# A change to a kernel

A Trainium2 kernel in raw Bass. Each change is traced through the code before it is run; then its result is given, and at the end why.

## The inputs

From the reference program:

~~~python
kernel_name = 'mk_gnn_resnorm_d1_gnn_r8_da2d11'
~~~

The reference program's inputs, by name, type and shape:

~~~text
x: float32 [6250, 128]
src: int32 [100000]
dst: int32 [100000]
L0_gnn_W_msg_1: float32 [128, 128]
L0_gnn_b_msg_1: float32 [128]
L0_gnn_W_msg_2: float32 [128, 128]
L0_gnn_b_msg_2: float32 [128]
L0_gnn_W_msg_3: float32 [128, 128]
L0_gnn_b_msg_3: float32 [128]
L0_gnn_W_att_1: float32 [256, 1]
L0_gnn_b_att_1: float32 [1]
L0_gnn_W_att_2: float32 [256, 1]
L0_gnn_b_att_2: float32 [1]
L0_gnn_W_att_3: float32 [256, 1]
L0_gnn_b_att_3: float32 [1]
L0_gnn_W_c1: float32 [256, 128]
L0_gnn_b_c1: float32 [128]
L0_gnn_W_c2: float32 [128, 128]
L0_gnn_b_c2: float32 [128]
~~~

## The kernel

This version passes the check below. Parts that the changes do not touch are left out, as marked.

~~~python
import itertools
import math
import numpy as np
import concourse.bass as bass
import concourse.mybir as mybir
from contextlib import ExitStack
P = 128
HEADS = 3
WIN = 48
TILES = 2
GROUP = TILES * P
ROW = P + HEADS
CHUNK = 4
COLS = CHUNK * P
UNIT = 8
DONE = float(1 << 20)
FAR = 64.0
BEYOND = 4096.0
PARTS = 3 * HEADS
CELL = 32
SUMS_AT = 64
FLT_MAX = 3.4028234663852886e38
EPS = 1e-5
DOWN = 2.0 ** 64
HOT = 3
HOT_GROUPS = 94
HOT_WIDTHS = (6, 9, 10)
PAIRS = 4
RING = 8
TWO, THREE = 2, 3
AHEAD = 3
NEAR = 6
HOTS = 4
Q_RING = 6
REGS = 16
class Straight:
    def __init__(self, nc):
        self.nc = nc
    def __enter__(self):
        return self
    def __exit__(self, *_):
        return False
    def sync(self, program):
        program(self.nc.sync)
    def scalar(self, program):
        program(self.nc.scalar)
    def vector(self, program):
        program(self.nc.vector)
    def gpsimd(self, program):
        program(self.nc.gpsimd)
    def tensor(self, program):
        program(self.nc.tensor)
def gnn_program(nc, x, x_t, src, dst, w_first, w_rest, b_rows, table, hot_table, near_table, q_table, out, n_edges):
    f32, bf16, i32 = mybir.dt.float32, mybir.dt.bfloat16, mybir.dt.int32
    ALU, ACT, AX = mybir.AluOpType, mybir.ActivationFunctionType, mybir.AxisListType.X
    n_nodes = x.shape[0]
    n_blocks = -(-n_nodes // P)
    n_cols = n_blocks * P
    n_pad = -(-max(n_cols, n_nodes + WIN) // 32) * 32
    n_chunks = -(-n_blocks // CHUNK)
    n_groups = -(-n_edges // GROUP)
    n_rows = -(-n_groups // P)
    full_groups = n_edges // GROUP
    tail_edges = n_edges - full_groups * GROUP
    pair = CHUNK // TILES
    n_hot = HOT_GROUPS
    hot_nodes = HOT * P
    assert n_hot <= min(P, full_groups) and n_hot % pair == 0
    f16, u16 = mybir.dt.float16, mybir.dt.uint16
    assert WIN <= P
    def blocks_of(c):
        return min(CHUNK, n_blocks - c * CHUNK)
    def width_of(g):
        if g < n_hot:
            return HOT_WIDTHS[g // CELL]
        share = min(1.0, (g // CELL + 1) * CELL / n_groups)
        mean = 2 * GROUP * n_nodes / n_edges * share
        return min(WIN, 4 * -(-int(mean + 12 * share + 2 + 3.99) // 4))
    COUNT_STEPS = -(-n_hot // PAIRS)
    HOT_AT = COUNT_STEPS + 2
    LONG = COUNT_STEPS
# ... lines 82 to 87 left out
    again_order = [tuple(range(g, min(g + pair, n_groups))) for g in range(0, n_groups, pair)]
    columns_most = max(len(u) * TILES * width_of(g) for u in first_order + again_order for g in u)
    assert (HEADS + 1) * columns_most <= 512 * TILES
    def nodes_of(c):
        return min(COLS, n_nodes - c * COLS)
    def block_nodes(i):
        return min(P, n_nodes - i * P)
    def tile_edges(g, h):
        return min(P, n_edges - g * GROUP - h * P)
    ctx = ExitStack()
    with ctx:
        def sb(name, shape, dt=f32):
            return ctx.enter_context(nc.sbuf_tensor(name, shape, dt))
        def sem(name):
            return ctx.enter_context(nc.semaphore(name))
        counts_flat = sb("counts", [P, hot_nodes * n_blocks], u16)
        counts = counts_flat[:, :].rearrange("p (b d) -> p b d", b=n_blocks)
        logits_or_x = sb("logits_or_x", [P, max(HEADS * hot_nodes, TWO * COLS)])
        hot_ld = logits_or_x[:, 0:HEADS * hot_nodes].rearrange("p (k d) -> p k d", k=HEADS)
        x_cols = logits_or_x[:, 0:TWO * COLS].rearrange("p (j n) -> p j n", j=TWO)
        cap = sb("cap", [P, n_rows])
        acc = sb("acc", [P, HEADS + 1, n_pad])
        sums_all = acc[SUMS_AT:SUMS_AT + HEADS + 1, HEADS, :]
        n_win = -(-n_groups // REGS) * REGS
        upper_words = n_win + (1 + HOTS) * COLS // 2 + Q_RING * UNIT // TILES * PARTS // 2
        side = sb("side", [P, max(NEAR * COLS // 2, upper_words)])
        near = side[0:WIN, 0:NEAR * COLS // 2].bitcast(bf16)
        win_row = side[SUMS_AT:SUMS_AT + 1, 0:n_win].bitcast(i32)
        assert WIN <= SUMS_AT and n_groups <= n_win <= n_rows * P
        rest_w = sb("rest_w", [P, 4 * P + 2 * HEADS + 1])
        w3, wc2 = rest_w[:, 0:P], rest_w[:, 3 * P:4 * P]
# ... lines 119 to 124 left out
        columns = sb("columns", [P, WIN])
        hot_cols = max(HOT_WIDTHS) * n_blocks
        columns_i = counts_flat[:, :].bitcast(i32)[:, 0:hot_cols]
        per_node = sb("per_node", [P, n_blocks, HEADS])
# ... lines 129 to 132 left out
        down_col = sb("down_col", [P, 1])
        refine = sb("refine", [P, CHUNK])
        less_col = sb("less_col", [P, 1])
        less_col_i = sb("less_col_i", [P, 1], i32)
        n_hot_w = HEADS * hot_nodes
        FIN = max(6 * COLS, THREE * n_hot_w)
        fin = sb("fin", [P, FIN])
        x_fin = fin[:, 0:2 * COLS].rearrange("p (j i f) -> p j i f", j=2, f=P)
        y_fin = fin[:, 2 * COLS:4 * COLS].rearrange("p (j i f) -> p j i f", j=2, f=P)
        v_fin = fin[:, 4 * COLS:5 * COLS].rearrange("p (i f) -> p i f", f=P)
        hidden = fin[:, 5 * COLS:6 * COLS]
        node_sums = sb("node_sums", [P, 2, CHUNK, HEADS + 1])
        scale = sb("scale", [P, 2, CHUNK, HEADS])
        stats = sb("stats", [P, 2, CHUNK, 6])
        moments = sb("moments", [P, 2, CHUNK, 2])
        spread = sb("spread", [P, 2, CHUNK])
        n_ids = n_rows * GROUP
        assert n_ids <= 4 * COLS
        HOT_RING = PAIRS * TILES
        n_lo, n_comb = HOT_RING * P // 2, HOT_RING * hot_cols // 2
        hot_lo = fin[:, 0:n_lo].bitcast(bf16).rearrange("p (j c) -> p j c", c=P)
        hot_comb = fin[:, n_lo:n_lo + n_comb].bitcast(bf16).rearrange("p (j c) -> p j c", c=hot_cols)
        at_index = n_lo + n_comb
        lo_t = fin[:, at_index:at_index + n_hot * TILES].rearrange("p (g h) -> p g h", h=TILES)
        at_index += n_hot * TILES
        comb_t = fin[:, at_index:at_index + n_hot * TILES].rearrange("p (g h) -> p g h", h=TILES)
        at_index += n_hot * TILES
        assert at_index >= n_ids
        iota16 = fin[:, at_index:at_index + hot_cols // 2].bitcast(f16)
        assert hot_cols % 2 == 0
        at_index += hot_cols // 2
        tally_sum = fin[:, at_index:at_index + max(HOT_WIDTHS)]
        at_index += max(HOT_WIDTHS)
        same = fin[:, at_index:at_index + GROUP // 2].bitcast(bf16)
        assert at_index + GROUP // 2 <= FIN
        hot_wt = fin[:, 0:THREE * n_hot_w].rearrange("p (j k d) -> p j k d", j=THREE, k=HEADS)
        hot_logit = sb("hot_logit", [P, TWO, hot_nodes])
        n_out = HOT * HEADS * (P + 1)
        assert n_out <= FIN - 2 * 2 * COLS
        hot_out = fin[:, FIN - n_out:FIN].rearrange("p (h k f) -> p h k f", h=HOT, k=HEADS)
        ids_i = fin[:, 0:n_ids].bitcast(i32).rearrange("p (r e) -> p r e", e=GROUP)
        dst_left = sb("dst_left", [P, n_rows, GROUP])
        src_t = sb("src_t", [P, TILES, n_groups], i32)
        dst_t = sb("dst_t", [P, n_groups, TILES], bf16)
        win_col = sb("win_col", [P, n_rows])
        wide = sb("wide", [P, n_rows])
        least = sb("least", [P, 1])
        least_all = sb("least_all", [1, 1])
        late = sb("late", [1, 1])
        more = sb("more", [1, 1], i32)
        WORK = 7536
        work = sb("work", [P, WORK])
        def area(at, *dims):
            n = 1
            for d in dims:
                n *= d
            view = work[:, at:at + n]
            if len(dims) == 2:
                view = view.rearrange("p (a b) -> p a b", a=dims[0])
            if len(dims) == 3:
                view = view.rearrange("p (a b c) -> p a b c", a=dims[0], b=dims[1])
            if len(dims) == 4:
                view = view.rearrange("p (a b c d) -> p a b c d", a=dims[0], b=dims[1], c=dims[2])
            return view, at + n
        bank = [ctx.enter_context(nc.psum_tensor(f"bank{i}", [P, 512], f32)) for i in range(8)]
        h1, at = area(0, 2, COLS)
        h2, at = area(at, 2, COLS)
        rows, at = area(at, THREE, CHUNK, ROW)
        T_RING = 5
        x_ring, at = area(at, T_RING, COLS)
        first_w, at = area(at, 2 * P + 2)
        w1, w2 = first_w[:, 0:P], first_w[:, P:2 * P]
        b1, b2 = first_w[:, 2 * P:2 * P + 1], first_w[:, 2 * P + 1:2 * P + 2]
        part_rest, at = area(at, n_blocks, HEADS)
        assert at <= WORK
        L1_BANKS, L2_BANKS, L3_BANK, LOGIT_BANK = (0, 1), (2, 5), 3, 6
        assert n_hot <= P < n_groups
        acc_flat = acc[:, :, :].rearrange("p k n -> p (k n)")
        n_zeros = HEADS * n_pad
        by_pool = 9 * n_zeros // 19
        by_act = -(-(n_zeros - by_pool) // n_chunks)
        COUNT_PIECES = 20
        piece = -(-(hot_nodes * n_blocks // 2) // COUNT_PIECES)
        zeroed = 1 + COUNT_PIECES + len(range(0, n_pad, piece)) + n_chunks
        s_wa = sem("s_wa")
        s_wu = sem("s_wu")
        s_x = [sem(f"s_x{c}") for c in range(n_chunks)]
        s_src = sem("s_src")
        s_ids = sem("s_ids")
        s_const = sem("s_const")
        s_cdve = sem("s_cdve")
        s_l1 = sem("s_l1")
        s_h1 = sem("s_h1")
        s_l2 = sem("s_l2")
        s_h2 = sem("s_h2")
        s_l3 = sem("s_l3")
        s_msg = sem("s_msg")
        s_pq = sem("s_pq")
        s_row = sem("s_row")
        s_tab = [sem(f"s_tab{j}") for j in range(THREE)]
        s_split = sem("s_split")
        s_zero = sem("s_zero")
        s_qt = sem("s_qt")
        s_dst = sem("s_dst")
        s_counts = sem("s_counts")
        SPLIT_STEPS = 5
        def split_parts(dve, chain, blocks):
            value = per_node[:, blocks, 0:HEADS]
            for j in range(3):
                part = parts[:, blocks, j * HEADS:(j + 1) * HEADS]
                chain(dve.tensor_copy(part, value))
                if j < 2:
                    chain(dve.tensor_tensor(part_rest[:, blocks, :], value, part, ALU.subtract))
                    value = part_rest[:, blocks, :]
        def chained(eng, s):
            count = [0]
            def chain(instruction):
                count[0] += 1
                instruction.then_inc(s, 1)
                eng.wait_ge(s, count[0])
            return chain
        def column(v):
            return v.rearrange("(p o) -> p o", o=1)
        with Straight(nc) as block:
            @block.sync
            def _(sp):
                def load_x(c):
                    n = nodes_of(c)
                    if c >= T_RING:
                        sp.wait_ge(s_l3, c - T_RING + 1)
                    sp.dma_start(x_ring[:, c % T_RING, 0:n], x_t[:, c * COLS:c * COLS + n]).then_inc(s_x[c], 16)
                def store_rows(c):
                    n = nodes_of(c)
                    sp.wait_ge(s_row, c + 1)
                    if n == COLS:
                        to = table[c * COLS:(c + 1) * COLS, :].rearrange("(i p) f -> p i f", p=P)
                        of = rows[:, c % THREE, :, :]
                    else:
                        to, of = table[c * COLS:n_nodes, :], rows[0:n, c % THREE, 0, :]
                    sp.dma_start(to, of).then_inc(s_tab[c % THREE], 16)
                def store_parts():
                    by_lane = q_table.rearrange("(p i) q -> p i q", i=n_blocks + 1)
                    sp.wait_ge(s_split, SPLIT_STEPS * n_chunks)
                    sp.dma_start(by_lane[0:P, :, :], parts[:, :, :]).then_inc(s_qt, 16)
                    sp.dma_start(by_lane[P:P + WIN, 0:n_blocks, :], parts[0:WIN, 1:n_blocks + 1, :]).then_inc(s_qt, 16)
# ... lines 278 to 295 left out
            def _(act):
# ... lines 297 to 299 left out
                for s in range(n_chunks + 3):
                    if s < n_chunks:
# ... lines 302 to 308 left out
                        if c >= 2:
                            act.wait_ge(s_l2, c - 1)
                        act.activation(h1[:, c % 2, 0:n], bank[L1_BANKS[c % 2]][:, 0:n], ACT.Relu,
                                       bias=b1[:, 0:1]).then_inc(s_h1, 1)
                    if 0 <= s - 3 < n_chunks:
                        d = s - 3
                        nb, m = blocks_of(d), min(nodes_of(d), P)
                        act.wait_ge(s_msg, d + 1)
                        act.activation(rows[0:m, d % THREE, 0:nb, 0:P], rows[0:m, d % THREE, 0:nb, 0:P],
                                       ACT.Relu).then_inc(s_row, 1)
            @block.vector
            def _(dve):
# ... lines 321 to 328 left out
                dve.memset(down_col[:, :], -0.5 * math.log(DOWN))
                for g in range(0, n_rows * P, CELL):
                    of = slice(g % P, g % P + CELL), slice(g // P, g // P + 1)
                    colder = max(g, min(n_hot, g + CELL - 1))
                    dve.memset(wide[of], float(width_of(min(colder, n_groups - 1))))
                    dve.memset(cap[of], float(n_nodes))
# ... lines 335 to 341 left out
                for s in range(n_chunks + 2):
                    if s < n_chunks:
# ... lines 344 to 349 left out
                        dve.tensor_scalar(h2[:, c % 2, 0:n], bank[L2_BANKS[c % 2]][:, 0:n], b2[:, 0:1], 0.0,
                                          ALU.add, ALU.max).then_inc(s_h2, 1)
                    if s == 0:
                        dve.wait_ge(s_wu, 32)
# ... lines 354 to 357 left out
                    if 0 <= s - 1 < n_chunks:
                        d = s - 1
                        nb, m = blocks_of(d), min(nodes_of(d), P)
                        mine = slice(d * CHUNK, d * CHUNK + nb)
                        dve.wait_ge(s_l3, d + 1)
                        if d >= THREE:
                            dve.wait_ge(s_tab[d % THREE], 16 * (d // THREE))
                        logits = bank[LOGIT_BANK + d % 2][0:m, 0:nb * 6].rearrange("p (i j) -> p i j", j=6)
                        dve.tensor_copy(rows[0:m, d % THREE, 0:nb, P:ROW], logits[:, :, 0:HEADS])
                        dve.tensor_tensor(per_node[0:m, mine, 0:HEADS], logits[:, :, HEADS:2 * HEADS],
                                          b_logit[0:m, :].unsqueeze(1).to_broadcast([m, nb, HEADS]),
                                          ALU.add).then_inc(s_pq, 1)
                        dve.tensor_tensor(rows[0:m, d % THREE, 0:nb, 0:P],
                                          bank[L3_BANK + d % 2][0:m, 0:nb * P].rearrange(
                                              "p (i f) -> p i f", f=P),
                                          b3_all[0:m, :].unsqueeze(1).to_broadcast([m, nb, P]),
                                          ALU.add).then_inc(s_msg, 1)
                    if 0 <= s - 2 < n_chunks:
                        d = s - 2
                        dve.wait_ge(s_pq, d + 1)
                        split_parts(dve, split_chain, slice(d * CHUNK, d * CHUNK + blocks_of(d)))
            @block.gpsimd
            def _(pool):
# ... lines 381 to 388 left out
                pool.wait_ge(s_counts, 1)
                pool.wait_ge(s_cdve, 2)
                pool.memset(acc_flat[:, 0:by_pool], 0.0).then_inc(s_zero, 1)
                zeros = counts_flat[:, :].bitcast(f32)
                n = hot_nodes * n_blocks // 2
                for at in range(0, n, piece):
                    pool.memset(zeros[:, at:min(at + piece, n)], 0.0).then_inc(s_zero, 1)
                for at in range(0, n_pad, piece):
                    pool.memset(acc[:, HEADS, at:min(at + piece, n_pad)], 0.0).then_inc(s_zero, 1)
            @block.tensor
            def _(pe):
                for s in range(n_chunks + 2):
                    if s < n_chunks:
                        c, n = s, nodes_of(s)
                        if c == 0:
                            pe.wait_ge(s_wa, 16)
                        pe.wait_ge(s_x[c], 16)
                        if c >= 2:
                            pe.wait_ge(s_h1, c - 1)
                        pe.matmul(bank[L1_BANKS[c % 2]][:, 0:n], w1[:, :], x_ring[:, c % T_RING, 0:n],
                                  start=True, stop=True).then_inc(s_l1, 1)
                    if 0 <= s - 1 < n_chunks:
                        c, n = s - 1, nodes_of(s - 1)
                        pe.wait_ge(s_h1, c + 1)
                        if c >= 2:
                            pe.wait_ge(s_h2, c - 1)
                        pe.matmul(bank[L2_BANKS[c % 2]][:, 0:n], w2[:, :], h1[:, c % 2, 0:n],
                                  start=True, stop=True).then_inc(s_l2, 1)
                    if 0 <= s - 2 < n_chunks:
                        c = s - 2
                        if c == 0:
                            pe.wait_ge(s_wu, 32)
                        pe.wait_ge(s_h2, c + 1)
                        if c >= 2:
                            pe.wait_ge(s_pq, c - 1)
                            pe.wait_ge(s_msg, c - 1)
                        for i in range(blocks_of(c)):
                            m = block_nodes(c * CHUNK + i)
                            pe.matmul(bank[L3_BANK + c % 2][0:m, i * P:(i + 1) * P],
                                      h2[:, c % 2, i * P:i * P + m], w3[:, :], start=True, stop=True)
                            last = pe.matmul(bank[LOGIT_BANK + c % 2][0:m, i * 6:(i + 1) * 6],
                                             x_ring[:, c % T_RING, i * P:i * P + m], w_logit[:, :],
                                             start=True, stop=True)
                        last.then_inc(s_l3, 1)
        gath, at = area(0, RING * CHUNK, ROW)
        dist, at2 = area(at, n_rows, GROUP)
        assert at2 <= WORK and n_rows * GROUP // 2 <= CHUNK * ROW
        dist_near = work[:, (RING - 1) * CHUNK * ROW:(RING - 1) * CHUNK * ROW + n_rows * GROUP // 2]
        dist_near = dist_near.bitcast(bf16).rearrange("p (r e) -> p r e", e=GROUP)
        short_most = max(len(u) * TILES * width_of(g) for u in again_order for g in u)
        n_wt = HEADS * max(THREE * short_most, TWO * columns_most)
        wt, at = area(at, 1, n_wt)
        mask, at = area(at, THREE, columns_most)
        logit, at = area(at, TWO, UNIT * HEADS)
        expo, at = area(at, TWO, UNIT * HEADS)
        a_col, at = area(at, THREE, UNIT, HEADS + 1)
        upper, on = side[SUMS_AT:SUMS_AT + WIN, :], n_win
        gap = upper[:, on:on + COLS // 2].bitcast(bf16)
        on += COLS // 2
        hot = upper[:, on:on + HOTS * COLS // 2].bitcast(bf16)
        on += HOTS * COLS // 2
        n_q = Q_RING * UNIT // TILES * PARTS // 2
        q_win = upper[:, on:on + n_q].bitcast(bf16).rearrange("p (j q) -> p j q", j=Q_RING)
        assert on + n_q == upper_words
        most = max(HOT_WIDTHS)
        start_hot, at = area(at, (hot_nodes + most) // 2)
        start_hot = start_hot.bitcast(bf16)
        tally_rows, at = area(at, most * (HEADS + 1) // 2)
        tally_rows = tally_rows.bitcast(bf16).rearrange("p (j k) -> p j k", k=HEADS + 1)
        at_free = at
        hit = logits_or_x[:, 0:n_rows * GROUP].rearrange("p (r e) -> p r e", e=GROUP)
        assert n_rows * GROUP <= HEADS * hot_nodes
        BLOCKS = 4
        hot_block, at = area(at, BLOCKS, 1 + ROW)
        assert at <= WORK
        LOGITS_BANK, SUM_BANKS, MASK_BANK, EXP_BANK, SIDE_BANKS = 1, (0, 2), 3, 4, (5, 6, 7)
        assert HOT * P <= HEADS * P and (HEADS + 1) * P <= 512
        LEFT_STEPS, LEFT_PE, LEFT_END = (0, 15, 16, 17), 18, 19
        assert LEFT_END < HOT_AT - 4 and LEFT_PE * PAIRS < n_hot
        COUNT_BANKS = SIDE_BANKS + (EXP_BANK,)
        FOUR = len(COUNT_BANKS)
        LEFT_FREE = (LEFT_PE + 1) * PAIRS - FOUR + 1
        LEFT_NEXT = (LEFT_PE + 1) * PAIRS
        LEFT_BANK = COUNT_BANKS[LEFT_NEXT % FOUR]
        hot_end = HOT_AT + n_blocks + 2
        HOT_ADDED = 3
        INDEX_STEPS = 5 + len(range(0, n_hot, CELL))
        edges = [0, CELL, SUMS_AT, n_hot]
        assert HOT_WIDTHS[0] <= HOT_WIDTHS[1] <= HOT_WIDTHS[2] and SUMS_AT == 2 * CELL
        tally_parts = [(slice(0, n_hot), d) for d in range(HOT_WIDTHS[0])]
        tally_parts += [(slice(a, b), d) for j, (a, b) in enumerate(zip(edges, edges[1:]))
                        for d in range(HOT_WIDTHS[0], HOT_WIDTHS[j])]
        assert LEFT_STEPS[0] + len(tally_parts) < LEFT_STEPS[1]
        sizes = [CHUNK] * (n_blocks // CHUNK - 1)
        rest = n_blocks - sum(sizes) - 1
        sizes += [rest - rest // 2, rest // 2, 1]
        finals = [(sum(sizes[:c]), nb) for c, nb in enumerate(sizes)]
        FINAL_EVERY, FINAL_STEPS = (4, 3), 7
        def expected_end(c):
            share = math.sqrt(min(1.0, sum(finals[c]) * P / n_nodes))
            most = share * n_edges + 6 * math.sqrt(share * (1 - share) * n_edges)
            return min(len(first_order) - 1, sum(u[-1] < int(most / GROUP) for u in first_order))
        final_at = []
        for c in range(len(finals) - 1):
            at_least = final_at[-1] + FINAL_EVERY[c % 2] if final_at else hot_end + HOT_ADDED
            if c >= len(finals) - 2:
                at_least = final_at[-1] + 3
            final_at.append(max(at_least, expected_end(c) + 2))
        ready = [min(at - 2, len(first_order) - 1) for at in final_at] + [len(first_order) - 1]
        final_at.append(max(final_at[-1] + 1, len(first_order)))
        LAST, LAST_FROM = len(finals) - 1, 2
        assert finals[LAST][1] == 1 and max(nb for b, nb in finals[LAST - 2:]) <= LAST_FROM
        assert final_at[LAST - 1] + 1 <= final_at[LAST] < final_at[LAST - 2] + FINAL_STEPS
        def first_slot(c):
            return LAST_FROM if c == LAST else 0
        def line(c):
            return 2 if c == LAST else c % 2
        def user(c, n):
            return c - n if c < LAST else c - 2 * n
        def least_node(i):
            return max([0] + [sum(finals[c]) * P for c in range(len(finals)) if ready[c] < i])
        node_limits = [0] * n_groups
        for i, u in enumerate(first_order):
# ... lines 512 to 516 left out
        s_prep = sem("s_prep")
        s_ptr = sem("s_ptr")
        s_left = sem("s_left")
        s_least = sem("s_least")
        s_gath = [sem(f"s_gath{j}") for j in range(RING)]
        s_fill = sem("s_fill")
        s_nt = sem("s_nt")
# ... lines 524 to 573 left out
        def final_banks(c):
            return (EXP_BANK, EXP_BANK, LOGITS_BANK) if c == LAST else SIDE_BANKS
        def halves(c):
            return [range(a, min(a + 2, finals[c][1])) for a in range(0, finals[c][1], 2)]
        def halves_to(c, half):
            return sum(len(halves(d)) for d in range(c)) + half + 1
        ADDED = HEADS - 1
        def scaled_to(c, half):
            return sum(ADDED * finals[d][1] for d in range(c)) + ADDED * sum(len(b) for b in halves(c)[:half + 1])
        def all_scaled(c):
            return scaled_to(c, len(halves(c)) - 1)
        def rows_of_final(c, ring, of):
            b, nb = finals[c]
            at = first_slot(c)
            whole = min(nb, n_nodes // P - b)
            pieces = []
            if whole > 0:
                pieces.append((ring[:, c % 2, at:at + whole, :],
                               of[b * P:(b + whole) * P, :].rearrange("(i p) f -> p i f", p=P)))
            if whole < nb:
                left = n_nodes - (b + whole) * P
                pieces.append((ring[0:left, c % 2, at + whole, :], of[(b + whole) * P:n_nodes, :]))
            return pieces
        def pieces_to(c):
            return sum(len(rows_of_final(d, x_fin, x)) for d in range(c + 1) if line(d) == line(c))
        def final_pe(pe, c, step, summed):
            b, nb = finals[c]
            at = first_slot(c)
            FIRST_BANK, SECOND_BANK, THIRD_BANK = final_banks(c)
# ... lines 603 to 646 left out
        def final_act(act, c, step):
            nb, two, at = finals[c][1], c % 2, first_slot(c)
            FIRST_BANK, SECOND_BANK, THIRD_BANK = final_banks(c)
# ... lines 650 to 674 left out
        FINAL_Y = 3
        def final_dve(dve, c, step):
            nb, two, at = finals[c][1], c % 2, first_slot(c)
            FIRST_BANK, SECOND_BANK, THIRD_BANK = final_banks(c)
# ... lines 679 to 742 left out
        def final_sp(sp):
            def load(c):
                if c >= 2:
                    sp.wait_ge(s_fy, FINAL_Y * user(c, 2) + 1)
                    sp.wait_ge(s_fr, user(c, 2) + 1)
                for to, of in rows_of_final(c, x_fin, x):
                    sp.dma_start(to, of).then_inc(s_xf[line(c)], 16)
                b, nb = finals[c]
                at, n = first_slot(c) * P, min(nb * P, n_nodes - b * P)
                sp.dma_start(x_cols[:, c % 2, at:at + n], x_t[:, b * P:b * P + n]).then_inc(s_xg[line(c)], 16)
            def store(c):
                sp.wait_ge(s_fn, c + 1)
                for of, to in rows_of_final(c, y_fin, out):
                    sp.dma_start(to, of).then_inc(s_fo[line(c)], 16)
            def stored():
                for j in range(3):
                    sp.wait_ge(s_fo[j], 16 * pieces_to(max(c for c in range(len(finals)) if line(c) == j)))
            return load, store, stored
        def edge_pass(first):
# ... lines 762 to 765 left out
            def taken(i, ring):
                return sum(at < place[i] + places[i] - ring for at in place) - 1
            def uses(i, ring):
                return sum(place[n] % ring == place[i] % ring for n in range(i + 1))
            def groups_to(i):
                return sum(len(u) for u in order[:i + 1])
            def n_tiles(i):
                return len(order[i]) * TILES
            def width(i):
                return width_of(order[i][0])
            n_long = sum(n > 1 for n in places)
            assert all(n > 1 for n in places[:n_long])
            def wt_of(i):
                at = i % TWO * HEADS * columns_most if i < n_long else i % THREE * HEADS * short_most
                return wt[:, 0, at:at + n_tiles(i) * HEADS * width(i)].rearrange("p (t q) -> p t q", t=n_tiles(i))
            def wt_user(i):
                return i - TWO if i < n_long else max(i - THREE, n_long - 1 if i < n_long + THREE else 0)
            def hot_of(i):
                at = place[i] % HOTS * COLS
                return hot[0:WIN, at:at + len(order[i]) * GROUP]
            def mask_of(i):
                return mask[:, i % THREE, 0:n_tiles(i) * width(i)].rearrange("p (t w) -> p t w", t=n_tiles(i))
            def rows_of(i):
                at = place[i] % RING * CHUNK
                return gath[:, at:at + n_tiles(i), :]
            def tiles_at(i, h):
                return max(0, min(CHUNK, n_tiles(i) - h * CHUNK))
            def rows_landed(eng, i):
                for h in range(places[i]):
                    slot = (place[i] + h) % RING
                    eng.wait_ge(s_gath[slot], 16 * sum(tiles_at(n, k) for n in range(i + 1) for k in range(places[n])
                                                       if (place[n] + k) % RING == slot))
            def near_of(i):
                at = place[i] % NEAR * COLS
                return near[:, at:at + len(order[i]) * GROUP]
            def near_landed(eng, i):
                eng.wait_ge(s_near[place[i] % NEAR], 16 * uses(i, NEAR))
            def q_landed(eng, i):
                eng.wait_ge(s_qw[i % Q_RING], 16 * sum(len(order[n]) for n in range(i % Q_RING, i + 1, Q_RING)))
            def final_steps(i):
                return [(c, i - at) for c, at in enumerate(final_at) if first and 0 <= i - at < FINAL_STEPS]
            n_steps = max(n_units, final_at[-1] + FINAL_STEPS) if first else n_units
            def by_dve(i):
                return first and HOT_AT <= i - AHEAD < HOT_AT + n_blocks
            def made_by(i, dve):
                return sum(-(-n_tiles(n) // CHUNK) for n in range(i) if by_dve(n) == dve)
            def near_used(eng, i):
                if by_dve(i):
                    eng.wait_ge(s_eq, made_by(i + 1, True))
                else:
                    eng.wait_ge(s_gap, made_by(i + 1, False))
            def one_hot_ready(eng, i):
                if by_dve(i):
                    eng.wait_ge(s_eq, made_by(i + 1, True))
                else:
                    eng.wait_ge(s_hot, made_by(i + 1, False))
            def window_registers(eng, end=n_groups, most=lambda g: n_nodes):
                regs = {}
                def window(g):
                    if g not in regs:
                        n = min(REGS - g % REGS, end - g)
                        fresh = [eng.alloc_register(f"win{first}_{g + j}") for j in range(n)]
                        eng.load(fresh, win_row[0:1, g:g + n])
                        for j in range(n):
                            regs[g + j] = eng.snap(fresh[j], donate=True, min_val=0, max_val=most(g + j))
                    return regs.pop(g)
                return window
            with Straight(nc) if first else nc.Block() as block:
                @block.gpsimd
                def _(pool):
# ... lines 836 to 839 left out
                    for n, u in enumerate(order):
                        if place[n] < RING <= place[n] + places[n]:
                            pool.wait_ge(s_nt, 16)
                        if taken(n, RING) >= 0:
                            pool.wait_ge(s_sum, groups_to(taken(n, RING)))
                        for j, g in enumerate(u):
                            for h in range(TILES):
                                t = j * TILES + h
                                pool.indirect_dma_start(
                                    out=rows_of(n)[:, t, :], out_offset=None, in_=table[:, :],
                                    in_offset=bass.IndirectOffsetOnAxis(ap=src_t[:, h, g:g + 1], axis=0),
                                ).then_inc(s_gath[(place[n] + t // CHUNK) % RING], 16)
                    for n in range(n_units - RING, n_units):
                        rows_landed(pool, n)
                @block.sync
                def _(sp):
                    def load_near(i):
                        n = len(order[i]) * GROUP
                        if taken(i, NEAR) >= 0:
                            near_used(sp, taken(i, NEAR))
                        at = order[i][0] * GROUP
                        sp.dma_start(near_of(i), near_table[at:at + n].partition_broadcast(WIN)).then_inc(
                            s_near[place[i] % NEAR], 16)
                    window = window_registers(sp)
                    def load_q(i):
                        if i >= Q_RING:
                            sp.wait_ge(s_q, i - Q_RING + 1)
                        for j, g in enumerate(order[i]):
                            node = window(g)
                            row = (node % P) * (n_blocks + 1) + node // P
                            sp.dma_start(q_win[0:WIN, i % Q_RING, j * PARTS:(j + 1) * PARTS],
                                         q_table[bass.ds(row, WIN, step=n_blocks + 1), :]).then_inc(s_qw[i % Q_RING], 16)
                    def load_block(b):
                        if b >= BLOCKS:
                            sp.wait_ge(s_hm, b - BLOCKS + 1)
                        m = block_nodes(b)
                        if b == 0:
                            sp.wait_ge(s_ones, 1)
                        sp.dma_start(hot_block[0:m, b % BLOCKS, 1:1 + ROW],
                                     table[b * P:b * P + m, :]).then_inc(s_hb[b % BLOCKS], 16)
                    load, store, stored = final_sp(sp)
                    sp.wait_ge(s_prep, 4)
                    sp.dma_start(near_table[:].rearrange("(r p e) -> p r e", r=n_rows, e=GROUP),
                                 dist_near[:, :, :]).then_inc(s_nt, 16)
                    sp.wait_ge(s_nt, 16)
# ... lines 885 to 895 left out
                    HOT_STORES = HOT_AT // 2
# ... lines 897 to 929 left out
                def _(pe):
                    even = bank[SIDE_BANKS[0]]
                    pe.wait_ge(s_prep, 2)
                    for r in range(n_rows):
                        last = pe.transpose(even[0:1, r * P:(r + 1) * P], win_col[:, r:r + 1], ident[:, :])
                    last.then_inc(s_ptr, 1)
                    pe.wait_ge(s_prep, 3)
                    for h in range(TILES):
                        for r in range(n_rows):
                            last = pe.transpose(bank[h][:, r * P:(r + 1) * P],
                                                dist[:, r, h * P:(h + 1) * P], ident[:, :])
                        last.then_inc(s_ptr, 1)
                    pe.wait_ge(s_prep, 5 + TILES)
                    def edge_q(i):
                        q_landed(pe, i)
                        one_hot_ready(pe, i)
                        if i >= 1:
                            pe.wait_ge(s_qs, i)
                        for t in range(n_tiles(i)):
                            last = pe.matmul(bank[LOGITS_BANK][:, t * PARTS:(t + 1) * PARTS],
                                             hot_of(i)[:, t * P:(t + 1) * P],
                                             q_win[0:WIN, i % Q_RING, t // TILES * PARTS:(t // TILES + 1) * PARTS],
                                             start=True, stop=True)
                        last.then_inc(s_q, 1)
# ... lines 954 to 1036 left out
                def _(act):
                    def hot_logits(b, k):
                        m = block_nodes(b)
                        if b == 0:
                            act.wait_ge(s_hl, 16 * (HEADS * HOT + 1))
                            act.wait_ge(s_cadd, n_hot)
                        act.wait_ge(s_hb[b % BLOCKS], 16 * (b // BLOCKS + 1))
                        n = HEADS * b + k
                        if n >= TWO:
                            act.wait_ge(s_he, n - TWO + 1)
                        act.activation(hot_logit[0:m, n % TWO, :], hot_ld[0:m, k, :], ACT.Relu,
                                       bias=hot_block[0:m, b % BLOCKS, 1 + P + k:2 + P + k]).then_inc(s_hr, 1)
                    def hot_exp(b, k):
                        m, n = block_nodes(b), HEADS * b + k
                        act.wait_ge(s_hr, n + 1)
                        if n >= 1:
                            act.wait_ge(s_hw, n)
                        act.activation(bank[EXP_BANK][0:m, 0:hot_nodes], hot_logit[0:m, n % TWO, :],
                                       ACT.Exp).then_inc(s_he, 1)
                    def one_hot(i):
# ... lines 1057 to 1060 left out
                        if taken(i, HOTS) >= 0:
                            act.wait_ge(s_q, taken(i, HOTS) + 1)
                        for h in range(-(-n // COLS)):
                            here = slice(h * COLS, min((h + 1) * COLS, n))
                            of = gap[0:WIN, 0:here.stop - here.start]
                            if before + h:
# ... lines 1067 to 1072 left out
                    def exps(i):
                        n = n_tiles(i) * HEADS
                        act.wait_ge(s_lg, i + 1)
                        if i >= TWO:
                            act.wait_ge(s_a, i - TWO + 1)
                        act.activation(expo[:, i % TWO, 0:n], logit[:, i % TWO, 0:n], ACT.Exp).then_inc(s_exp, 1)
# ... lines 1079 to 1094 left out
                    def tally(n):
                        cell, d = tally_parts[n]
                        if n == 0:
                            act.wait_ge(s_left, 1)
                            act.wait_ge(s_hd, 1)
                        else:
                            act.wait_ge(s_tally, 2 * n)
                        act.activation(same[cell, :], hit[cell, 0, :], ACT.Abs, bias=columns[cell, d:d + 1],
                                       scale=-1.0).then_inc(s_tally, 1)
                        act.wait_ge(s_tally, 2 * n + 1)
                        act.activation(same[cell, :], same[cell, :], ACT.Relu, bias=one_col[cell, 0:1], scale=-1.0,
                                       accum_out=tally_sum[cell, d:d + 1]).then_inc(s_tally, 1)
                    def mask_copy(i):
                        act.wait_ge(s_mask, i + 1)
                        if i >= 1:
                            act.wait_ge(s_wt, i)
                        n = n_tiles(i) * width(i)
                        act.copy(bank[MASK_BANK][:, 0:n], mask_of(i).rearrange("p t w -> p (t w)")).then_inc(s_mcopy, 1)
# ... lines 1113 to 1142 left out
                def _(dve):
# ... lines 1144 to 1147 left out
                    else:
                        chain(dve.tensor_scalar_min(win_col[:, :], win_col[:, :], float(n_nodes)))
                    chain(dve.tensor_tensor(dist[:, :, :], dst_left[:, :, :],
                                            win_col[:, :].unsqueeze(2).to_broadcast([P, n_rows, GROUP]),
                                            ALU.subtract))
                    chain(dve.tensor_scalar_min(dist_near[:, :, :], dist[:, :, :], FAR))
                    dve.wait_ge(s_ptr, 1)
                    chain(dve.tensor_copy(win_row[0:1, :], bank[SIDE_BANKS[0]][0:1, 0:n_win]))
# ... lines 1156 to 1159 left out
                    if first:
# ... lines 1161 to 1165 left out
                        chain(dve.tensor_tensor(limit[0:1, :], bank[SIDE_BANKS[0]][0:1, 0:n_groups], limit[0:1, :],
                                                ALU.is_lt))
                        chain(dve.tensor_reduce(late[:, :], limit[0:1, :], AX, ALU.max))
                    dve.wait_ge(s_fill, 1)
                    if first:
# ... lines 1171 to 1186 left out
                    def one_hots(step):
                        for g in range(step * PAIRS, min((step + 1) * PAIRS, n_hot)):
                            n = width_of(g) * n_blocks
                            if g >= PAIRS:
                                dve.wait_ge(s_ct, (g - PAIRS + 1) * TILES)
                            for h in range(TILES):
                                t = g * TILES + h
                                dve.tensor_scalar(hot_comb[:, t % HOT_RING, 0:n], iota16[:, 0:n],
                                                  comb_t[:, g, h:h + 1], None, ALU.is_equal).then_inc(s_oh, 1)
                    def add_counts(step):
                        if step == 0:
                            dve.wait_ge(s_zero, zeroed)
                        for g in range(step * PAIRS, min((step + 1) * PAIRS, n_hot)):
                            w = width_of(g)
                            start = hot_window(g)
                            dve.wait_ge(s_ct, (g + 1) * TILES)
                            if g >= 1:
                                dve.wait_ge(s_cadd, g)
                            here = counts[:, :, bass.ds(start, w)]
                            dve.tensor_tensor(here, here, bank[COUNT_BANKS[g % FOUR]][:, 0:w * n_blocks].rearrange(
                                "p (b d) -> p b d", d=w), ALU.add).then_inc(s_cadd, 1)
                    def tally_hot():
                        dve.memset(tally_sum[:, :], 0.0)
                        dve.memset(tally_rows[:, :, :], 0.0)
                        dve.memset(start_hot[:, 0:most], 0.0)
                        dve.tensor_scalar(start_hot[0:n_hot, most:most + hot_nodes], iota16[0:n_hot, 0:hot_nodes],
                                          win_col[0:n_hot, 0:1], None, ALU.is_equal).then_inc(s_hd, 1)
                    def tally_done():
                        dve.wait_ge(s_hd, 1)
                        dve.wait_ge(s_tally, 2 * len(tally_parts))
                        dve.tensor_copy(tally_rows[0:n_hot, :, HEADS], tally_sum[0:n_hot, :]).then_inc(s_hd, 1)
                    def hot_weights(b, k):
                        m, n = block_nodes(b), HEADS * b + k
                        dve.wait_ge(s_he, n + 1)
                        if b >= THREE:
                            dve.wait_ge(s_hm, b - THREE + 1)
                        dve.scalar_tensor_tensor(hot_wt[0:m, b % THREE, k, :], bank[EXP_BANK][0:m, 0:hot_nodes],
                                                 FLT_MAX, counts[0:m, b, :], ALU.min, ALU.mult).then_inc(s_hw, 1)
                    def copy_hot():
                        dve.wait_ge(s_hm, n_blocks)
                        for h in range(HOT):
                            dve.tensor_copy(hot_out[:, h, :, :], bank[SIDE_BANKS[h]][:, 0:HEADS * (P + 1)].rearrange(
                                "p (k f) -> p k f", k=HEADS)).then_inc(s_hc, 1)
# ... lines 1230 to 1242 left out
                    def one_hot(i):
                        if taken(i, HOTS) >= 0:
                            dve.wait_ge(s_q, taken(i, HOTS) + 1)
                        near_landed(dve, i)
                        dve.tensor_scalar(hot_of(i), near_of(i), less_col[0:WIN, 0:1], 0.0, ALU.add, ALU.is_equal).then_inc(s_eq, 1)
                    def left(step):
# ... lines 1249 to 1251 left out
                        if step == 0:
                            last = dve.tensor_tensor(hit[:, :, :], dst_left[:, :, :],
                                                     win_col[:, :].unsqueeze(2).to_broadcast([P, n_rows, GROUP]),
                                                     ALU.subtract)
                        elif step == 1:
                            last = dve.tensor_tensor(hit[:, :, :], hit[:, :, :],
                                                     wide[:, :].unsqueeze(2).to_broadcast([P, n_rows, GROUP]),
                                                     ALU.is_lt)
                        elif step == 2:
# ... lines 1261 to 1266 left out
                    def another_pass():
                        dve.wait_ge(s_least, 1)
                        dve.tensor_reduce(least_all[:, :], bank[LEFT_BANK][0:1, 0:P], AX,
                                          ALU.min).then_inc(s_left, 1)
                        dve.wait_ge(s_left, len(LEFT_STEPS) + 1)
                        if first:
                            dve.scalar_tensor_tensor(more[:, :], least_all[:, :], DONE, late[:, :],
                                                     ALU.is_lt, ALU.max).then_inc(s_left, 1)
                        else:
                            dve.tensor_scalar(more[:, :], least_all[:, :], DONE, None, ALU.is_lt).then_inc(s_left, 1)
                    window = window_registers(dve)
                    def masks(i):
                        u = order[i]
                        if i >= THREE:
                            dve.wait_ge(s_sum, groups_to(i - THREE))
                        n, w = n_tiles(i), width(i)
                        at = dst_t[:, u[0]:u[-1] + 1, :].rearrange("p g h -> p (g h)")
                        dve.tensor_tensor(mask_of(i),
                                          columns[:, 0:w].unsqueeze(1).to_broadcast([P, n, w]),
                                          at.unsqueeze(2).to_broadcast([P, n, w]),
                                          ALU.is_equal).then_inc(s_mask, 1)
                    def logits_of(i):
                        n = n_tiles(i)
                        mine = logit[:, i % TWO, 0:n * HEADS].rearrange("p (t k) -> p t k", k=HEADS)
                        dve.wait_ge(s_q, i + 1)
                        dve.tensor_reduce(mine, bank[LOGITS_BANK][:, 0:n * PARTS].rearrange(
                            "p (t j k) -> p t k j", j=3, k=HEADS), AX, ALU.add).then_inc(s_qs, 1)
                        rows_landed(dve, i)
                        dve.wait_ge(s_qs, i + 1)
                        dve.tensor_tensor(mine, mine, rows_of(i)[:, 0:n, P:ROW], ALU.add).then_inc(s_lg, 1)
                    def weights(i):
                        n, w = n_tiles(i), width(i)
# ... lines 1299 to 1301 left out
                        dve.tensor_scalar(a_col[:, i % THREE, 0:n, 0:HEADS],
                                          expo[:, i % TWO, 0:n * HEADS].rearrange("p (t k) -> p t k", k=HEADS),
                                          1.0, FLT_MAX, ALU.max, ALU.min).then_inc(s_a, 1)
                        dve.wait_ge(s_mcopy, i + 1)
                        dve.wait_ge(s_a, i + 1)
# ... lines 1307 to 1369 left out
        def more_known(eng):
            eng.wait_ge(s_left, len(LEFT_STEPS) + 2)
        def branch(finish=None):
            nc.regs_load(more_reg, more[0:1, 0:1])
            if finish:
                finish()
            nc.br_cmp(more_reg, 0, on_true="pass_end", on_false="pass_again", comp_op="IS_EQ",
                      engines=mybir.ALL_ENGINES)
# ... lines 1378 to 1388 left out
                def _(pe):
                    for c in range(len(finals)):
                        for step in range(FINAL_STEPS):
                            final_pe(pe, c, step, None)
                @block.scalar
                def _(act):
                    for c in range(len(finals)):
                        for step in range(FINAL_STEPS):
                            final_act(act, c, step)
                @block.vector
                def _(dve):
                    for c in range(len(finals)):
                        for step in range(FINAL_STEPS):
                            final_dve(dve, c, step)
                @block.sync
                def _(sp):
                    load, store, stored = final_sp(sp)
                    for c in range(2):
                        load(c)
                    for c in range(len(finals)):
                        if c + 2 < len(finals):
                            load(c + 2)
                        store(c)
                    stored()
            branch()
        nc.switch_bb("pass_end")
_INS = ["x", "src", "dst",
# ... lines 1416 to 1418 left out
def laid_out(v):
    n_edges = v["src"].shape[0]
    n_groups = -(-n_edges // GROUP)
    n_rows = -(-n_groups // P)
    src = np.zeros(n_groups * GROUP, v["src"].dtype)
    src[:n_edges] = v["src"]
    dst = np.full(n_rows * P * GROUP, int(DONE), v["dst"].dtype)
    dst[:n_edges] = v["dst"]
    columns = lambda names: [v[f"L0_gnn_{name}"].reshape(P, -1) for name in names]
# ... lines 1428 to 1440 left out
def kernel(**inputs):
# ... lines 1442 to 1445 left out
    for name, v in laid_out({name: np.asarray(inputs[name]) for name in _INS}).items():
        arrays[f"in_{name}"] = np.ascontiguousarray(v)
        a[name] = nc.dram_tensor(f"in_{name}", v.shape, mybir.dt.from_np(v.dtype), kind="ExternalInput").ap()
    n, d = inputs["x"].shape
    table = nc.dram_tensor("message_table", (n, ROW), mybir.dt.float32, kind="Internal").ap()
    hot_table = nc.dram_tensor("hot_logits", (HEADS * HOT * P,), mybir.dt.float32, kind="Internal").ap()
    n_near = -(-inputs["src"].shape[0] // (GROUP * P)) * GROUP * P
    near_table = nc.dram_tensor("near_nodes", (n_near,), mybir.dt.bfloat16, kind="Internal").ap()
    q_table = nc.dram_tensor("logit_parts", ((P + WIN) * (-(-n // P) + 1), PARTS), mybir.dt.bfloat16, kind="Internal").ap()
    out = nc.dram_tensor("out", (n, d), mybir.dt.float32, kind="ExternalOutput").ap()
# ... lines 1456 to 1460 left out
~~~

## The check

Each version is built for the chip and then run in the instruction-level simulator with its race detector on. The run must end, and the outputs must be finite and agree with the reference within bounds. A version can fail by a data race, a semaphore race, a deadlock, NaN or inf, wrong values, a read of memory that it has not written, or a refusal by the build. The simulator fills memory that was never written with NaN and refuses most reads of bytes that still belong to an earlier tile.

## Change 1, to the kernel above

~~~diff
--- before.py
+++ after.py
@@ -26,7 +26,7 @@
 HOT_GROUPS = 94
 HOT_WIDTHS = (6, 9, 10)
 PAIRS = 4
-RING = 8
+RING = 6
 TWO, THREE = 2, 3
 AHEAD = 3
 NEAR = 6
@@ -180,7 +180,7 @@
         least_all = sb("least_all", [1, 1])
         late = sb("late", [1, 1])
         more = sb("more", [1, 1], i32)
-        WORK = 7536
+        WORK = 6592
         work = sb("work", [P, WORK])
         def area(at, *dims):
             n = 1
@@ -195,10 +195,11 @@
                 view = view.rearrange("p (a b c d) -> p a b c d", a=dims[0], b=dims[1], c=dims[2])
             return view, at + n
         bank = [ctx.enter_context(nc.psum_tensor(f"bank{i}", [P, 512], f32)) for i in range(8)]
-        h1, at = area(0, 2, COLS)
+        rows, at = area(0, THREE, CHUNK, ROW)
+        h1, at = area(at, 2, COLS)
         h2, at = area(at, 2, COLS)
-        rows, at = area(at, THREE, CHUNK, ROW)
         T_RING = 5
+        x_ring_at = at
         x_ring, at = area(at, T_RING, COLS)
         first_w, at = area(at, 2 * P + 2)
         w1, w2 = first_w[:, 0:P], first_w[:, P:2 * P]
@@ -431,7 +432,7 @@
                                              start=True, stop=True)
                         last.then_inc(s_l3, 1)
         gath, at = area(0, RING * CHUNK, ROW)
-        dist, at2 = area(at, n_rows, GROUP)
+        dist, at2 = area(max(at, x_ring_at), n_rows, GROUP)
         assert at2 <= WORK and n_rows * GROUP // 2 <= CHUNK * ROW
         dist_near = work[:, (RING - 1) * CHUNK * ROW:(RING - 1) * CHUNK * ROW + n_rows * GROUP // 2]
         dist_near = dist_near.bitcast(bf16).rearrange("p (r e) -> p r e", e=GROUP)
~~~

### Trace

1. The diff by hunk.
 - `RING = 8` becomes 6: `gath`, the `s_gath` list, `rows_of`, `rows_landed`, Pool's `taken(n, RING)`, `dist_near`.
 - `WORK` 7536 becomes 6592: `work` and every `area`.
 - `rows` moves to the front, `h1` and `h2` follow, and `x_ring_at` is new.
 - `dist` starts at `max(at, x_ring_at)`.

2. First-phase layout in words. ROW=131, so `rows` is 3·4·131=1572 at 0..1572. `h1` is 1572..2596, `h2` 2596..3620, `x_ring` 3620..6180, `first_w` 6180..6438. `part_rest` takes 3·n_blocks more. Count results use `0:w * n_blocks` of a 512-word bank with w up to 10, so n_blocks ≤ 51 and the end is ≤ 6591. The assertion on 6592 holds.

3. Edge-phase layout. `gath` is 24·131=3144 words, formerly 4192. The areas from `wt` on start 1048 lower at unchanged sizes. They ended by 7536 before, so they end by 6488 now. The `hit` assertion gives n_rows·256 ≤ 1152, so n_rows ≤ 4; `dist` ends by 3620+1024=4644. `dist_near` is 2620..3132 at most, inside slot 5 (2620..3144). `work` shrinks by 3776 bytes per partition, so space is no concern.

4. Can DVE write `dist_near` or `dist` while PE still reads `h2` or `x_ring`? The first pass has no block barrier. DVE at s=n_chunks runs d=n_chunks-1 and waits `s_l3` for n_chunks. That increment sits on the last logit matmul; the Trainium skill's TensorE page says matmuls complete in program order. All `h2` and `x_ring` reads are therefore over. ACT's `h1` writes came earlier in the same chain. The questioned overlap is ordered.

5. Can DVE damage `rows` while the last stores read it? `dist_near` begins at 2620 and `dist` at 3620, both beyond 1572. `wt` begins at 3144, also beyond. No overlap.

6. Do gathers race with `rows`, `h1`, `h2`? Slots 0..2 are exactly `rows`; slots 3 and 4 cover `h1` and 24 words of `h2`; slot 5 covers more `h2`. Pool's opening waits are left out. A gather reads `table`, which needs every store complete, and each store follows `s_row`, hence `s_msg` and `s_l3`. Such a table wait covers all these words. Slot 5 also has `dist_near`: `place[n] < RING <= place[n] + places[n]` picks the first-lap unit reaching slot 5. With two-place units at 0,2,4 it is the third; it waits `s_nt` at 16, after the store DMA has read `dist_near`. That full count is completion, as the DMA page requires.

7. Can a two-place unit wrap past slot 5? Long units come first by the `n_long` assertion, so with two places each their places are even; 6 is even, giving slots 0-1, 2-3, 4-5. One-place units never wrap. `near` already uses modulus 6 in the same form. `rows_landed` counts per slot by the same modulus. The final loop covers the last six units, hence every slot if those are one-place.

8. Does the smaller ring deadlock? Long unit n: places below 2n-4 give `taken` = n-3. Gather 3 waits sums of unit 0, gather 10 those of unit 7. DVE's `masks(i)` already waits `groups_to(i - THREE)`, and `logit`, `expo` and long `wt` have two slots. A three-unit window matches those depths. One-place units retain six in flight. The call order of `logits_of` against `weights` is left out, so no printed cycle appears.

9. Does `dist` now overlap a later area differently? `wt` at 3144 is not moved by `at2`; `dist` is 476..1500 words into these areas, formerly 0..1024. DVE writes `wt`, `mask` and `logit`, while PE transposes `dist` before `s_ptr` increments. The conversion to `dst_t` must consume those transposes before masks; its lines are left out. ACT writes `expo` only after `s_lg`, produced later by DVE.

10. `hot_block` moves 1048 words down, from the old tail into `x_ring`/`first_w` territory. SP's block loads follow `sp.wait_ge(s_prep, 4)`, which DVE signals after its whole first phase, and that includes the `s_l3` wait. Is the ones column equally late? The write signalling `s_ones` is left out; no printed line makes it early. Any `part_rest` words touched are finished too, because DVE's splits precede the preparation chain.

11. New operands have unchanged dtypes, partition counts and engines; the bf16 views start at whole words. The riskiest new access is DVE's `dist_near` over `h2`, closed by the final `dve.wait_ge(s_l3, d + 1)`. The hidden ones-column write and stage order leave some risk. The printed lines point to a pass.

Verdict before the run: it passes the check (chance of passing: 74 in 100).

### Result

The version passed the check. It also gave the right result on a Trainium2 chip.

## Why change 1 passed

A near version failed with a data race:

~~~text
RaceCondition: Single-core race (core 0)
WRITE(work) without proper synchronization with prior op READ(work) that updates s_tab2 to 64, but this WRITE only waited on s_tab2 >= 48. The prior op is SDMA packets on HWDGE queue of SP (qSPDynamicHW) engines 0,1,2,3,4,5,6,7,8,9,10,11,12,13,14,15 (#28 on engine 0).
Prior Instruction I-97 :  SP DMACopy wait:S[s_row]>=12 out=[dt.float32@message_table_set+737792:[[131, 128], [16768, 4], [1, 131]]] in=[dt.float32@work_set+3096:[[6592, 128], [131, 4], [1, 131]]] queue=qSPDynamicHW mode=Copy oob_is_err=True cce_op=AluOpType.bypass single_packet=False ant_dge_precooked=True  update:S[s_tab2]+=16
[cut]
~~~

From that version to this one:

~~~diff
--- before.py
+++ after.py
@@ -196,8 +196,9 @@
             return view, at + n
         bank = [ctx.enter_context(nc.psum_tensor(f"bank{i}", [P, 512], f32)) for i in range(8)]
-        h1, at = area(0, 2, COLS)
+        rows, at = area(0, THREE, CHUNK, ROW)
+        h1, at = area(at, 2, COLS)
         h2, at = area(at, 2, COLS)
-        rows, at = area(at, THREE, CHUNK, ROW)
         T_RING = 5
+        x_ring_at = at
         x_ring, at = area(at, T_RING, COLS)
         first_w, at = area(at, 2 * P + 2)
@@ -432,5 +433,5 @@
                         last.then_inc(s_l3, 1)
         gath, at = area(0, RING * CHUNK, ROW)
-        dist, at2 = area(at, n_rows, GROUP)
+        dist, at2 = area(max(at, x_ring_at), n_rows, GROUP)
         assert at2 <= WORK and n_rows * GROUP // 2 <= CHUNK * ROW
         dist_near = work[:, (RING - 1) * CHUNK * ROW:(RING - 1) * CHUNK * ROW + n_rows * GROUP // 2]
~~~

In the passing version `rows` fills words 0 to 1572 of `work`, `h1` ends at 2596, `h2` at 3620, and `x_ring` follows. `dist_near` starts at 5·524 = 2620 and `dist` at `max(at, x_ring_at)` = 3620. With these two DVE thus writes only over `h2` and `x_ring`. Their last readers are PE matmuls, closed by `dve.wait_ge(s_l3, d + 1)` at the last `d`.

The near version kept `rows` behind `h1` and `h2`, at 2048 to 3620, while the smaller `gath` ended at 3144. `dist` at 3144 then fell on row slot 2, which starts at 2048 + 2·524 = 3096, the offset in the message. I-97 waits `s_row` at 12, so it is the store of chunk 11, the fourth on `s_tab2`, reaching 64. DVE's last wait there is `16 * (d // THREE)` = 48 for d = 11. The cut message does not name the writer; it is likely DVE's `dist` subtract.

The rule, from the message and the DMA page: a store's source is free for DVE only after a wait on the store's own full count, or on something ordered after the store's reads. With `RING = 8` the protection was placement: `dist_near` at 3668 and `dist` at 4192, above `rows`. `rows, at = area(0, THREE, CHUNK, ROW)` restores that separation. Whether the `max` is also needed was not run.

The trace in hindsight. The forecast was right. Step 5 decided it: preparation writes begin at 2620 and `rows` ends at 1572, so unfinished stores are untouched. Step 4 closes what those writes cover instead, through `s_l3`.



Step 6 rests on Pool's unseen opening waits, since gather slots 0 to 2 are exactly `rows`. Step 7 infers the long units' places from lines left out. Step 9 relies on the unseen `dst_t` conversion, and step 10 on the unseen `s_ones` write and on an address for `hot_block` that the printed lines do not fix. The pass settles these for the simulated run, along with step 8's open question of call order. The chip run gave the right result, though one run does not prove every ordering.

To carry over. When a ring shrinks and later buffers slide down over an earlier phase's memory, recompute the word ranges and compare them with sources of DMA stores still in flight. A wait that lags one ring behind does not cover the last stores.
